# Norm-square scratch rebuilt as eight shared buffers, with token-norm sums moved to GpSimd and finer argument slots

A Trainium2 kernel in raw Bass for eight cores, reviewed for correctness before it was run.

## The reference

~~~python
import numpy as np
import jax
import jax.numpy as jnp
def _softmax(x, axis=-1):
    return jax.nn.softmax(x, axis=axis)
def _gelu(x):
    return jax.nn.gelu(x, approximate=True)
def _silu(x):
    return jax.nn.silu(x)
def _sigmoid(x):
    return jax.nn.sigmoid(x)
def _layernorm(x, axis=-1, eps=1e-5):
    m = jnp.mean(x, axis=axis, keepdims=True)
    v = jnp.var(x, axis=axis, keepdims=True)
    return (x - m) / jnp.sqrt(v + eps)
def _scatter_add(tgt, idx, src, axis=0):
    return tgt.at[idx].add(src)
def _segment_sum(src, seg, n):
    return jax.ops.segment_sum(src, seg, n)
kernel_name = 'mk_seq_postln_d1_jaxref_1024_9d717e'
def setup_inputs(seed: int = 0):
    np.random.seed(seed)
    _w = jnp.asarray
    def _L0_attn_setup():
        import jax, jax.numpy as jnp
        import numpy as np
        import math
        NUM_RFS = 1024
        DIM = 1024
        OUT_DIM = 1024
        B, S = (4, 2048)
        def _rfs(xw, ab, AB, gs):
            dot_products = jnp.einsum('...d,rd->...r', xw, ab[:, None] * gs)
            correction = (0.5 * jnp.sum(xw * xw, axis=-1))[..., None] * (ab * ab)
            return 1.0 / math.sqrt(NUM_RFS) * AB * jnp.exp(dot_products - correction)
        key = jax.random.key(seed)
        k1, k2, k3, k4 = jax.random.split(key, 4)
        x = jax.random.normal(k1, (B, S, DIM), dtype=jnp.float32) * 0.03
        input_weights = jax.random.normal(k2, (OUT_DIM, DIM), dtype=jnp.float32) * 0.03
        xis = jax.random.uniform(k3, (NUM_RFS,), dtype=jnp.float32) * 0.5
        proj_matrix = jax.random.normal(k4, (NUM_RFS, DIM), dtype=jnp.float32)
        return {'x': x, 'input_weights': input_weights, 'xis': xis, 'proj_matrix': proj_matrix}
    _L0_attn_in = _L0_attn_setup()
    def _L0_ffn_setup():
        import jax, jax.numpy as jnp
        import numpy as np
        DIM = 1024
        HIDDEN = 3072
        SCALE = 1.0 / 127.0
        def _dequant(w_int, dtype):
            return w_int.astype(dtype) * jnp.asarray(SCALE, dtype)
        key = jax.random.key(seed)
        k_x, k_g, k_u, k_d = jax.random.split(key, 4)
        x = jax.random.normal(k_x, (4, 2048, DIM), dtype=jnp.float32)
        w_gate = jax.random.randint(k_g, (HIDDEN, DIM), -127, 128, dtype=jnp.int32)
        w_up = jax.random.randint(k_u, (HIDDEN, DIM), -127, 128, dtype=jnp.int32)
        w_down = jax.random.randint(k_d, (DIM, HIDDEN), -127, 128, dtype=jnp.int32)
        return {'x': x, 'w_gate': w_gate, 'w_up': w_up, 'w_down': w_down}
    _L0_ffn_in = _L0_ffn_setup()
    _d = {
        "L0_attn_x": _L0_attn_in["x"],
        "L0_attn_input_weights": _L0_attn_in["input_weights"],
        "L0_attn_xis": _L0_attn_in["xis"],
        "L0_attn_proj_matrix": _L0_attn_in["proj_matrix"],
        "L0_ffn_w_gate": _L0_ffn_in["w_gate"],
        "L0_ffn_w_up": _L0_ffn_in["w_up"],
        "L0_ffn_w_down": _L0_ffn_in["w_down"],
    }
    _x0 = _d["L0_attn_x"]
    _d["L0_attn_x"] = jax.random.normal(jax.random.fold_in(jax.random.key(seed), 1), (2, 8192, 1024), dtype=_x0.dtype)
    del _x0
    return _d
def reference(L0_attn_x, L0_attn_input_weights, L0_attn_xis, L0_attn_proj_matrix, L0_ffn_w_gate, L0_ffn_w_up, L0_ffn_w_down):
    def _L0_attn_ref(x, input_weights, xis, proj_matrix):
        import jax, jax.numpy as jnp
        import numpy as np
        import math
        NUM_RFS = 1024
        DIM = 1024
        OUT_DIM = 1024
        B, S = (4, 2048)
        def _rfs(xw, ab, AB, gs):
            dot_products = jnp.einsum('...d,rd->...r', xw, ab[:, None] * gs)
            correction = (0.5 * jnp.sum(xw * xw, axis=-1))[..., None] * (ab * ab)
            return 1.0 / math.sqrt(NUM_RFS) * AB * jnp.exp(dot_products - correction)
        ab = xis
        AB = jnp.exp(xis)
        weights = _rfs(input_weights, ab, AB, proj_matrix)
        feats = _rfs(x, ab, AB, proj_matrix)
        return jnp.einsum('bsr,or->bso', feats, weights)
    def _L0_ffn_ref(x, w_gate, w_up, w_down):
        import jax, jax.numpy as jnp
        import numpy as np
        DIM = 1024
        HIDDEN = 3072
        SCALE = 1.0 / 127.0
        def _dequant(w_int, dtype):
            return w_int.astype(dtype) * jnp.asarray(SCALE, dtype)
        wg = _dequant(w_gate, x.dtype)
        wu = _dequant(w_up, x.dtype)
        wd = _dequant(w_down, x.dtype)
        gate = jnp.einsum('bsd,hd->bsh', x, wg)
        up = jnp.einsum('bsd,hd->bsh', x, wu)
        h = jax.nn.silu(gate) * up
        return jnp.einsum('bsh,dh->bsd', h, wd)
    x = L0_attn_x
    x = _layernorm(x + _L0_attn_ref(x, L0_attn_input_weights, L0_attn_xis, L0_attn_proj_matrix), axis=-1)
    x = _layernorm(x + _L0_ffn_ref(x, L0_ffn_w_gate, L0_ffn_w_up, L0_ffn_w_down), axis=-1)
    return x
~~~

## The kernel before

This version passed the check below.

~~~python
import math
import numpy as np
import ml_dtypes
import concourse.bass as bass
import concourse.mybir as mybir
from concourse.bass_utils import run_bass_kernel_spmd
F32 = mybir.dt.float32
BF16 = mybir.dt.bfloat16
I8 = mybir.dt.int8
AF = mybir.ActivationFunctionType
OP = mybir.AluOpType
NCORES = 8
D = 1024
H = 3072
T = 2048
TILE = 512
NT = T // TILE
NM = T // 128
DK = D // 128
RC = D // 128
HC = H // 128
LN32 = math.log(32.0)
KB = 1024
SBUF0 = 16512
ENGINES = ("sync", "gpsimd", "vector", "scalar", "tensor")
class Prog:
    def __init__(self, nc):
        self.nc = nc
        self.q = {e: [] for e in ENGINES}
        self.sem = {}
        self.count = {}
        self.waited = {}
    def counter(self, name):
        if name not in self.sem:
            self.sem[name] = self.nc.alloc_semaphore(name)
            self.count[name] = 0
        return self.sem[name]
    def wait(self, eng, *tokens):
        for tok in tokens:
            if tok is None:
                continue
            name, val = tok
            if self.waited.get((eng, name), 0) >= val:
                continue
            self.waited[eng, name] = val
            self.q[eng].append(lambda e, h=self.sem[name], v=val: e.wait_ge(h, v))
    def run(self, eng, fn, *tokens):
        self.wait(eng, *tokens)
        self.q[eng].append(fn)
    def mark(self, eng, fn, *tokens, by=1, name=None):
        self.wait(eng, *tokens)
        name = name or "s_" + eng
        h = self.counter(name)
        self.count[name] += by
        self.q[eng].append(lambda e: fn(e).then_inc(h, by))
        return name, self.count[name]
    def dma(self, eng, name, dst, src, *tokens):
        return self.mark(eng, lambda e: e.dma_start(dst, src), *tokens, by=16, name=name)
def build_nc():
    nc = bass.Bass("TRN2", target_bir_lowering=False)
    xfm_h = nc.dram_tensor("xfm", [128, NT * 4096], F32, kind="ExternalInput")
    xtok_h = nc.dram_tensor("xtok", [T, D], F32, kind="ExternalInput")
    projT_h = nc.dram_tensor("projT", [128, 8192], F32, kind="ExternalInput")
    iwT_h = nc.dram_tensor("iwT", [128, 8192], F32, kind="ExternalInput")
    wgu_h = nc.dram_tensor("wgu", [128, HC * 2048], I8, kind="ExternalInput")
    wd_h = nc.dram_tensor("wd", [128, HC * 1024], I8, kind="ExternalInput")
    xisc_h = nc.dram_tensor("xisc", [128, DK], F32, kind="ExternalInput")
    out_h = nc.dram_tensor("out", [T, D], F32, kind="ExternalOutput")
    p = Prog(nc)
    def at(name, kb, cols, dt):
        return nc.alloc_sbuf_tensor_at(name, [128, cols], dt, offset=SBUF0 + int(kb * KB))
    ident = at("ident", 0, 128, BF16)
    identsrc = at("identsrc", 0.25, 128, BF16)
    ones32 = at("ones32", 0.5, 128, F32)
    xisc = at("xisc_sb", 1, DK, F32)
    biasx = at("biasx", 1.0625, DK, F32)
    lnst = at("lnst", 1.125, 8 * 8, F32)
    proj = at("proj", 2, 8192, BF16)
    iw = at("iw", 18, 8192, BF16)
    x1k = at("x1k", 2, NM * 1024, BF16)
    xf = at("xf", 34, NT * 4096, BF16)
    x1t = at("x1t", 34, NT * 4096, BF16)
    wt = at("wt", 66, 8192, BF16)
    fe = at("fe", 82, NT * 4096, BF16)
    hact = at("hact", 66, HC * 1024, BF16)
    xtok = at("xtok_sb", 114, 4 * 1024, F32)
    z1 = at("z1", 130, 3 * 1024, F32)
    sbc = at("sbc", 142, 2 * 512, F32)
    swbc = at("swbc", 146, 1024, F32)
    sq = at("sq", 150, 2 * 1024, F32)
    acc = at("acc", 158, 1024, F32)
    arg = at("arg", 162, 2 * 1024, F32)
    junk = at("junk", 170, 1024, BF16)
    sqw = at("sqw", 114, 7 * 1024, F32)
    wdb = at("wdb", 114, HC * 1024, BF16)
    z2 = at("z2", 162, 2 * 1024, F32)
    NRING = 4
    ring = at("ring", 174, NRING * 4096, BF16)
    P = nc.alloc_psum_tensor("P", [128, 8 * 512], F32)
    def bank(b, n=1):
        return P[:, b * 512:(b + n) * 512]
    freed = {b: None for b in range(8)}
    t_xis = p.dma("sync", "ld_xis", xisc[:, :], xisc_h[:, :])
    t_src = p.mark("vector", lambda e: e.memset(identsrc[:, :], 1.0))
    t_ones = p.mark("vector", lambda e: e.memset(ones32[:, :], 1.0))
    t_bias = p.mark("vector", lambda e: e.tensor_scalar_add(biasx[:, :], xisc[:, :], -LN32), t_xis)
    def load(name, dst, src, *tokens):
        return p.dma("gpsimd", name, dst, src, *tokens)
    ld_x, ld_pj, ld_iw = {}, {}, {}
    def load_x(t, k):
        o = t * 4096 + k * 1024
        ld_x[t, k] = load(f"ld_x{t}{k}", xf[:, o:o + 1024], xfm_h[:, o:o + 1024])
    def load_pj(g, k):
        o = g * 4096 + k * 1024
        ld_pj[g, k] = load(f"ld_pj{g}{k}", proj[:, o:o + 1024], projT_h[:, o:o + 1024])
    for k in range(4):
        load_x(0, k)
        load_pj(0, k)
    t_ident = p.mark("gpsimd", lambda e: e.affine_select(
        ident[:, :], identsrc[:, :], [[-1, 128]], OP.is_equal, 0.0, base=0, channel_multiplier=1), t_src)
    for k in range(4):
        load_pj(1, k)
    for t in (1, 2, 3):
        for k in range(4):
            load_x(t, k)
    for k in range(4):
        ld_iw[k] = load(f"ld_iw{k}", iw[:, k * 2048:(k + 1) * 2048], iwT_h[:, k * 2048:(k + 1) * 2048])
    ld_ring = {}
    def load_ring(n, *tokens):
        s = n % NRING
        c = n % (HC // 2)
        ld_ring[n] = load(f"ld_ring{s}", ring[:, s * 4096:(s + 1) * 4096],
                          wgu_h[:, c * 4096:(c + 1) * 4096], *tokens)
    for n in range(NRING):
        load_ring(n)
    ld_xt = {}
    z1_read = {}
    def load_xt(i):
        s = i % 4
        first = (ld_iw[3], t_accw) if i == 0 else ()
        ld_xt[i] = p.dma("sync", f"ld_xt{s}", xtok[:, s * 1024:(s + 1) * 1024],
                         xtok_h[i * 128:(i + 1) * 128, :], *first, z1_read.get(i - 4))
    sq_used = {}
    sq_n = [0]
    acc_done = [None]
    def square_sum(t):
        last = None
        for k in range(4):
            n = sq_n[0]
            sq_n[0] += 1
            s = n % 2
            if k == 0:
                buf = acc[:, :]
                busy = acc_done[0]
            else:
                buf = sq[:, s * 1024:(s + 1) * 1024]
                busy = sq_used.get(s)
            o = t * 4096 + k * 1024
            t_sq = p.mark("scalar", lambda e, buf=buf, o=o: e.activation(
                buf, xf[:, o:o + 1024], AF.Square), ld_x[t, k], busy)
            if k == 0:
                last = t_sq
            else:
                last = p.mark("vector", lambda e, buf=buf: e.tensor_tensor(
                    acc[:, :], acc[:, :], buf, OP.add), t_sq, last)
                sq_used[s] = last
        return last
    def square_sum_w():
        buf = lambda k: swbc[:, :] if k == 0 else sqw[:, (k - 1) * 1024:k * 1024]
        t_sq = [p.mark("scalar", lambda e, k=k: e.activation(
            buf(k), iw[:, k * 1024:(k + 1) * 1024], AF.Square), ld_iw[k // 2]) for k in range(8)]
        lo, hi = t_sq[0], t_sq[4]
        for k in range(1, 4):
            lo = p.mark("gpsimd", lambda e, k=k: e.tensor_tensor(buf(0), buf(0), buf(k), OP.add), t_sq[k], lo)
        for k in range(5, 8):
            hi = p.mark("vector", lambda e, k=k: e.tensor_tensor(buf(4), buf(4), buf(k), OP.add), t_sq[k], hi)
        return p.mark("vector", lambda e: e.tensor_tensor(buf(0), buf(0), buf(4), OP.add), lo, hi)
    s_ready = {}
    def norm_x(t):
        t_acc = square_sum(t)
        return p.mark("vector", lambda e: e.tensor_tensor(
            acc[:, 0:512], acc[:, 0:512], acc[:, 512:1024], OP.add), t_acc)
    sbc_used = {}
    def norm_x_mm(t, t_acc, b):
        t_mm = p.mark("tensor", lambda e: e.matmul(
            bank(b), ones32[:, :], acc[:, 0:512], start=True, stop=True), t_acc, t_ones, freed[b])
        acc_done[0] = t_mm
        o = (t % 2) * 512
        s_ready[t] = p.mark("scalar", lambda e: e.activation(
            sbc[:, o:o + 512], bank(b), AF.Copy, scale=-0.5), t_mm, sbc_used.get(t - 2))
        freed[b] = s_ready[t]
    unit = [0]
    arg_used = {}
    arg_n = [0]
    t_exp = {}
    def evict_exp(ps, sb, t_s, rc, width, out, t_mm):
        s = arg_n[0] % 2
        arg_n[0] += 1
        a = arg[:, s * 1024:s * 1024 + width]
        t_arg = p.mark("vector", lambda e: e.scalar_tensor_tensor(
            a, sb, xisc[:, rc:rc + 1], ps, OP.mult, OP.add), t_mm, t_s, t_xis, arg_used.get(s))
        t_out = p.mark("scalar", lambda e: e.activation(
            out, a, AF.Exp, bias=biasx[:, rc:rc + 1], scale=xisc[:, rc:rc + 1]), t_arg, t_bias)
        arg_used[s] = t_out
        return t_arg, t_out
    def feat_mm(rc, dk, t, b, g):
        lhsT = proj[:, g * 4096 + dk * 512 + (rc % 4) * 128:g * 4096 + dk * 512 + (rc % 4) * 128 + 128]
        rhs = xf[:, t * 4096 + dk * 512:t * 4096 + (dk + 1) * 512]
        fn = lambda e: e.matmul(bank(b), lhsT, rhs, start=(dk == 0), stop=(dk == DK - 1))
        w = (ld_x[t, dk // 2], ld_pj[g, dk // 2], freed[b] if dk == 0 else None)
        if dk == DK - 1:
            return p.mark("tensor", fn, *w)
        p.run("tensor", fn, *w)
        return None
    def feat_unit(t, g, mid=None):
        b0 = 4 * (unit[0] % 2)
        unit[0] += 1
        toks = {}
        for dk in range(DK):
            if dk == 6 and mid is not None:
                mid((b0 + 7) % 8)
            for j in range(4):
                toks[j] = feat_mm(4 * g + j, dk, t, b0 + j, g)
        return b0, toks
    def feat_evict(t, g, b0, toks):
        for j in range(4):
            rc = 4 * g + j
            o = (t % 2) * 512
            freed[b0 + j], t_exp[t, rc] = evict_exp(
                bank(b0 + j), sbc[:, o:o + 512], s_ready[t], rc, 512,
                fe[:, t * 4096 + rc * 512:t * 4096 + (rc + 1) * 512], toks[j])
            sbc_used[t] = freed[b0 + j]
    t_wexp = {}
    def w_mm(rc, dk, oh, b):
        lhsT = proj[:, (rc // 4) * 4096 + dk * 512 + (rc % 4) * 128:(rc // 4) * 4096 + dk * 512 + (rc % 4) * 128 + 128]
        rhs = iw[:, dk * 1024 + oh * 512:dk * 1024 + (oh + 1) * 512]
        fn = lambda e: e.matmul(bank(b), lhsT, rhs, start=(dk == 0), stop=(dk == DK - 1))
        w = (ld_iw[dk // 2], freed[b] if dk == 0 else None)
        if dk == DK - 1:
            return p.mark("tensor", fn, *w)
        p.run("tensor", fn, *w)
        return None
    def w_unit(n, mid=None):
        b0 = 4 * (unit[0] % 2)
        unit[0] += 1
        toks = {}
        for dk in range(DK):
            for j in range(2):
                for oh in range(2):
                    toks[j] = w_mm(2 * n + j, dk, oh, b0 + 2 * j + oh)
        if mid is not None:
            mid((b0 + 4) % 8 + 2)
        return b0, toks
    sw_ready = [None]
    def w_evict(n, b0, toks):
        for j in range(2):
            rc = 2 * n + j
            t_arg, t_wexp[rc] = evict_exp(bank(b0 + 2 * j, 2), swbc[:, :], sw_ready[0], rc, 1024,
                                          wt[:, rc * 1024:(rc + 1) * 1024], toks[j])
            freed[b0 + 2 * j] = freed[b0 + 2 * j + 1] = t_arg
    def norm_w_mm(t_acc):
        def mid(b):
            for h in range(2):
                t_mm = p.mark("tensor", lambda e, h=h: e.matmul(
                    bank(b + h), ones32[:, :], swbc[:, h * 512:(h + 1) * 512], start=True, stop=True),
                    t_acc, freed[b + h])
            sw_ready[0] = p.mark("scalar", lambda e: e.activation(
                swbc[:, :], bank(b, 2), AF.Copy, scale=-0.5), t_mm)
            freed[b] = freed[b + 1] = sw_ready[0]
        return mid
    t_acc = norm_x(0)
    u = feat_unit(0, 0)
    norm_x_mm(0, t_acc, 7)
    feat_evict(0, 0, *u)
    u = feat_unit(0, 1)
    feat_evict(0, 1, *u)
    t_acc = norm_x(1)
    u = feat_unit(1, 0, mid=lambda b: norm_x_mm(1, t_acc, b))
    feat_evict(1, 0, *u)
    t_acc2 = norm_x(2)
    u = feat_unit(1, 1)
    feat_evict(1, 1, *u)
    u = feat_unit(2, 0, mid=lambda b: norm_x_mm(2, t_acc2, b))
    feat_evict(2, 0, *u)
    t_acc3 = norm_x(3)
    u = feat_unit(2, 1)
    feat_evict(2, 1, *u)
    u = feat_unit(3, 0, mid=lambda b: norm_x_mm(3, t_acc3, b))
    t_accw = square_sum_w()
    feat_evict(3, 0, *u)
    for n in range(4):
        u = w_unit(n, mid=norm_w_mm(t_accw) if n == 0 else None)
        w_evict(n, *u)
    u = feat_unit(3, 1)
    feat_evict(3, 1, *u)
    t_mm1 = ("s_tensor", p.count["s_tensor"])
    ln_done = {}
    def ln_stats(n, z, t_z):
        c = 8 * (n % 8)
        col = lambda j: lnst[:, c + j:c + j + 1]
        t_m = p.mark("vector", lambda e: e.tensor_scalar_mul(col(1), col(0), -1.0 / D), t_z)
        t_m2 = p.mark("vector", lambda e: e.scalar_tensor_tensor(
            col(2), col(1), -1.0, col(1), OP.mult, OP.mult), t_m)
        t_v = p.mark("vector", lambda e: e.tensor_scalar_add(col(3), col(2), 1e-5), t_m2)
        t_s = p.mark("scalar", lambda e: e.activation(junk[:, :], z, AF.Square, accum_out=col(4)), t_z)
        t_l = p.mark("scalar", lambda e: e.activation(
            col(5), col(4), AF.Ln, bias=col(3), scale=1.0 / D), t_v, t_s)
        t_r = p.mark("scalar", lambda e: e.activation(col(6), col(5), AF.Exp, scale=-0.5), t_l)
        return col(1), col(6), t_r
    def attn_mm(i, oh, rc, b):
        t, m = divmod(i, 4)
        lhsT = fe[:, t * 4096 + rc * 512 + m * 128:t * 4096 + rc * 512 + (m + 1) * 128]
        rhs = wt[:, rc * 1024 + oh * 512:rc * 1024 + (oh + 1) * 512]
        fn = lambda e: e.matmul(bank(b), lhsT, rhs, start=(rc == 0), stop=(rc == RC - 1))
        w = (t_exp[t, rc], t_wexp[rc], freed[b] if rc == 0 else None)
        if rc == RC - 1 and oh == 1:
            return p.mark("tensor", fn, *w)
        p.run("tensor", fn, *w)
        return None
    ln1 = {}
    def attn(i):
        b0 = 2 * (i % 3)
        for rc in range(RC):
            for oh in range(2):
                tok = attn_mm(i, oh, rc, b0 + oh)
        load_xt(i)
        s = i % 3
        z = z1[:, s * 1024:(s + 1) * 1024]
        xt = xtok[:, (i % 4) * 1024:(i % 4 + 1) * 1024]
        c = 8 * (i % 8)
        t_z = p.mark("vector", lambda e: e.scalar_tensor_tensor(
            z, bank(b0, 2), 1.0, xt, OP.mult, OP.add, accum_out=lnst[:, c:c + 1]),
            tok, ld_xt[i], ln1.get(i - 3))
        freed[b0] = freed[b0 + 1] = t_z
        z1_read[i] = t_z
        negm, rstd, t_r = ln_stats(i, z, t_z)
        o = i * 1024
        ln1[i] = p.mark("vector", lambda e: e.tensor_scalar(
            x1k[:, o:o + 1024], z, negm, rstd, OP.add, OP.mult), t_r, t_mm1)
    t_x1t = {}
    def turn(i):
        t, m = divmod(i, 4)
        b = 6 + i % 2
        pt = bank(b).bitcast(BF16)
        for dk in range(DK):
            fn = lambda e, dk=dk: e.transpose(
                pt[:, dk * 128:(dk + 1) * 128], x1k[:, i * 1024 + dk * 128:i * 1024 + (dk + 1) * 128], ident[:, :])
            if dk == DK - 1:
                tok = p.mark("tensor", fn)
            else:
                p.run("tensor", fn, ln1[i], t_ident, freed[b] if dk == 0 else None)
        dst = x1t[:, t * 4096:(t + 1) * 4096].rearrange("p (dk n) -> p dk n", dk=DK)[:, :, m * 128:(m + 1) * 128]
        src = pt.rearrange("p (dk n) -> p dk n", dk=DK)
        t_x1t[i] = freed[b] = p.mark("scalar", lambda e: e.activation(dst, src, AF.Copy), tok, t_mm1)
    for i in range(NM):
        attn(i)
        if i >= 2:
            turn(i - 2)
    ld_wd = {}
    ring_free = {}
    t_h = {}
    def ffn_mm(n, w, j, hc, dk, b, pss):
        s = n % NRING
        o = s * 4096 + (hc % 2) * 2048 + w * 1024 + dk * 128
        t = 2 * pss + j
        lhsT = ring[:, o:o + 128]
        rhs = x1t[:, t * 4096 + dk * 512:t * 4096 + (dk + 1) * 512]
        fn = lambda e: e.matmul(bank(b), lhsT, rhs, start=(dk == 0), stop=(dk == DK - 1))
        w = (ld_ring[n], t_x1t[4 * t + 3], freed[b] if dk == 0 else None)
        if dk == DK - 1:
            return p.mark("tensor", fn, *w)
        p.run("tensor", fn, *w)
        return None
    def ffn_hc(pss, hc):
        n = pss * (HC // 2) + hc // 2
        b0 = 4 * ((hc + 1) % 2)
        toks = {}
        for w in range(2):
            for j in range(2):
                for dk in range(DK):
                    toks[w, j] = ffn_mm(n, w, j, hc, dk, b0 + 2 * w + j, pss)
        if hc % 2 == 1:
            ring_free[n] = toks[1, 1]
            if n + NRING < HC:
                load_ring(n + NRING, toks[1, 1])
        for j in range(2):
            o = hc * 1024 + j * 512
            h = hact[:, o:o + 512]
            freed[b0 + j] = p.mark("scalar", lambda e, j=j, h=h: e.activation(
                h, bank(b0 + j), AF.Silu, scale=1.0 / 127.0), toks[0, j])
            t_h[pss, hc] = freed[b0 + 2 + j] = p.mark("vector", lambda e, j=j, h=h: e.scalar_tensor_tensor(
                h, bank(b0 + 2 + j), 1.0 / 16129.0, h, OP.mult, OP.mult), toks[1, j], freed[b0 + j])
    st_out = {}
    ln2 = {}
    def down_mm(m, hc, oh, b, pss):
        lhsT = hact[:, hc * 1024 + m * 128:hc * 1024 + (m + 1) * 128]
        rhs = wdb[:, hc * 1024 + oh * 512:hc * 1024 + (oh + 1) * 512]
        fn = lambda e: e.matmul(bank(b), lhsT, rhs, start=(hc == 0), stop=(hc == HC - 1))
        w = (t_h[pss, hc], ld_wd[hc // 8], freed[b] if hc == 0 else None)
        if hc == HC - 1 and oh == 1:
            return p.mark("tensor", fn, *w)
        p.run("tensor", fn, *w)
        return None
    def down(pss, m):
        i = 8 * pss + m
        b0 = 2 * (i % 4)
        for hc in range(HC):
            for oh in range(2):
                tok = down_mm(m, hc, oh, b0 + oh, pss)
        s = i % 2
        z = z2[:, s * 1024:(s + 1) * 1024]
        c = 8 * (i % 8)
        t_z = p.mark("vector", lambda e: e.scalar_tensor_tensor(
            z, bank(b0, 2), 1.0, x1k[:, i * 1024:(i + 1) * 1024], OP.mult, OP.add, accum_out=lnst[:, c:c + 1]),
            tok, st_out.get(i - 2))
        freed[b0] = freed[b0 + 1] = t_z
        negm, rstd, t_r = ln_stats(i, z, t_z)
        ln2[i] = p.mark("vector", lambda e: e.tensor_scalar(z, z, negm, rstd, OP.add, OP.mult), t_r)
        st_out[i] = p.dma("sync", f"st{s}", out_h[i * 128:(i + 1) * 128, :], z, ln2[i])
    for pss in range(2):
        for hc in range(HC):
            ffn_hc(pss, hc)
            if pss == 0 and hc == 0:
                turn(NM - 2)
            if pss == 0 and hc == 1:
                turn(NM - 1)
                for k in range(3):
                    ld_wd[k] = load(f"ld_wd{k}", wdb[:, k * 8192:(k + 1) * 8192],
                                    wd_h[:, k * 8192:(k + 1) * 8192], ln1[NM - 1])
        for m in range(8):
            down(pss, m)
    p.wait("sync", *[st_out[i] for i in range(NM - 2, NM)])
    with nc.Block() as block:
        @block.sync
        def _(e):
            for f in p.q["sync"]:
                f(e)
        @block.gpsimd
        def _(e):
            for f in p.q["gpsimd"]:
                f(e)
        @block.vector
        def _(e):
            for f in p.q["vector"]:
                f(e)
        @block.scalar
        def _(e):
            for f in p.q["scalar"]:
                f(e)
        @block.tensor
        def _(e):
            for f in p.q["tensor"]:
                f(e)
    return nc
_NC_CACHE = None
def _get_nc():
    global _NC_CACHE
    if _NC_CACHE is None:
        _NC_CACHE = build_nc()
    return _NC_CACHE
def kernel(L0_attn_x, L0_attn_input_weights, L0_attn_xis, L0_attn_proj_matrix,
           L0_ffn_w_gate, L0_ffn_w_up, L0_ffn_w_down):
    x = np.asarray(L0_attn_x, dtype=np.float32)
    iw = np.asarray(L0_attn_input_weights, dtype=np.float32)
    xis = np.asarray(L0_attn_xis, dtype=np.float32)
    proj = np.asarray(L0_attn_proj_matrix, dtype=np.float32)
    wg = np.asarray(L0_ffn_w_gate, dtype=np.int32)
    wu = np.asarray(L0_ffn_w_up, dtype=np.int32)
    wd = np.asarray(L0_ffn_w_down, dtype=np.int32)
    def pack(mT, nchunk):
        f = mT.shape[1]
        return np.ascontiguousarray(
            mT.reshape(nchunk, 128, f).transpose(1, 0, 2).reshape(128, nchunk * f))
    xr = x.reshape(16384, D)
    xfmT = xr.T
    projT = np.ascontiguousarray(
        proj.T.reshape(DK, 128, 2, 512).transpose(1, 2, 0, 3).reshape(128, 8192))
    iwT = pack(np.ascontiguousarray(iw.T), DK)
    gu = np.stack([wg.astype(np.int8).reshape(HC, 128, DK, 128), wu.astype(np.int8).reshape(HC, 128, DK, 128)])
    wgu = np.ascontiguousarray(gu.transpose(4, 1, 0, 3, 2).reshape(128, HC * 2048))
    wdT = pack(np.ascontiguousarray(wd.T.astype(np.int8)), HC)
    xisc = np.ascontiguousarray(xis.reshape(DK, 128).T)
    in_maps = []
    for c in range(NCORES):
        xfc = xfmT[:, c * T:(c + 1) * T].reshape(DK, 128, NT, TILE)
        xfc = np.ascontiguousarray(
            xfc.transpose(1, 2, 0, 3).reshape(128, NT * 4096))
        in_maps.append(dict(
            xfm=xfc, xtok=np.ascontiguousarray(xr[c * T:(c + 1) * T]),
            projT=projT, iwT=iwT, wgu=wgu, wd=wdT, xisc=xisc))
    nc = _get_nc()
    res = run_bass_kernel_spmd(nc, in_maps, core_ids=list(range(NCORES)))
    out = np.concatenate([res.results[c]["out"] for c in range(NCORES)], axis=0)
    return out.reshape(2, 8192, D)
~~~

## The change

The change gives the squared-norm computation of both the tokens and the input weights one set of eight 4 KiB buffers, `sqb(0)` to `sqb(7)`, with even token tiles using the first four and odd tiles the last four. The per-tile additions move from the vector engine to GpSimd. The final fold of two column halves becomes an accumulating pair of ones-matmuls, so the vector engine is left free to evict feature banks. The exponent argument buffer is also cut into four 512-column slots so that more evictions can be in flight.

~~~diff
--- before.py
+++ after.py
@@ -86,13 +86,12 @@
     xtok = at("xtok_sb", 114, 4 * 1024, F32)
     z1 = at("z1", 130, 3 * 1024, F32)
     sbc = at("sbc", 142, 2 * 512, F32)
     swbc = at("swbc", 146, 1024, F32)
-    sq = at("sq", 150, 2 * 1024, F32)
-    acc = at("acc", 158, 1024, F32)
+    sq7 = at("sq7", 150, 1024, F32)
     arg = at("arg", 162, 2 * 1024, F32)
     junk = at("junk", 170, 1024, BF16)
-    sqw = at("sqw", 114, 7 * 1024, F32)
+    sq = at("sq", 114, 7 * 1024, F32)
     wdb = at("wdb", 114, HC * 1024, BF16)
     z2 = at("z2", 162, 2 * 1024, F32)
     NRING = 4
     ring = at("ring", 174, NRING * 4096, BF16)
@@ -139,53 +138,40 @@
         s = i % 4
         first = (ld_iw[3], t_accw) if i == 0 else ()
         ld_xt[i] = p.dma("sync", f"ld_xt{s}", xtok[:, s * 1024:(s + 1) * 1024],
                          xtok_h[i * 128:(i + 1) * 128, :], *first, z1_read.get(i - 4))
-    sq_used = {}
-    sq_n = [0]
-    acc_done = [None]
+    def sqb(k):
+        return sq[:, k * 1024:(k + 1) * 1024] if k < 7 else sq7[:, :]
+    sq_read = {}
     def square_sum(t):
-        last = None
-        for k in range(4):
-            n = sq_n[0]
-            sq_n[0] += 1
-            s = n % 2
-            if k == 0:
-                buf = acc[:, :]
-                busy = acc_done[0]
-            else:
-                buf = sq[:, s * 1024:(s + 1) * 1024]
-                busy = sq_used.get(s)
-            o = t * 4096 + k * 1024
-            t_sq = p.mark("scalar", lambda e, buf=buf, o=o: e.activation(
-                buf, xf[:, o:o + 1024], AF.Square), ld_x[t, k], busy)
-            if k == 0:
-                last = t_sq
-            else:
-                last = p.mark("vector", lambda e, buf=buf: e.tensor_tensor(
-                    acc[:, :], acc[:, :], buf, OP.add), t_sq, last)
-                sq_used[s] = last
+        k0 = 4 * (t % 2)
+        o = t * 4096
+        t_sq = [p.mark("scalar", lambda e, k=k: e.activation(
+            sqb(k0 + k), xf[:, o + k * 1024:o + (k + 1) * 1024], AF.Square),
+            ld_x[t, k], sq_read.get(t - 2)) for k in range(4)]
+        last = t_sq[0]
+        for k in range(1, 4):
+            last = p.mark("gpsimd", lambda e, k=k: e.tensor_tensor(
+                sqb(k0), sqb(k0), sqb(k0 + k), OP.add), t_sq[k], last)
         return last
     def square_sum_w():
-        buf = lambda k: swbc[:, :] if k == 0 else sqw[:, (k - 1) * 1024:k * 1024]
         t_sq = [p.mark("scalar", lambda e, k=k: e.activation(
-            buf(k), iw[:, k * 1024:(k + 1) * 1024], AF.Square), ld_iw[k // 2]) for k in range(8)]
+            sqb(k), iw[:, k * 1024:(k + 1) * 1024], AF.Square),
+            ld_iw[k // 2], sq_read[2 + k // 4]) for k in range(8)]
         lo, hi = t_sq[0], t_sq[4]
         for k in range(1, 4):
-            lo = p.mark("gpsimd", lambda e, k=k: e.tensor_tensor(buf(0), buf(0), buf(k), OP.add), t_sq[k], lo)
+            lo = p.mark("gpsimd", lambda e, k=k: e.tensor_tensor(sqb(0), sqb(0), sqb(k), OP.add), t_sq[k], lo)
         for k in range(5, 8):
-            hi = p.mark("vector", lambda e, k=k: e.tensor_tensor(buf(4), buf(4), buf(k), OP.add), t_sq[k], hi)
-        return p.mark("vector", lambda e: e.tensor_tensor(buf(0), buf(0), buf(4), OP.add), lo, hi)
+            hi = p.mark("vector", lambda e, k=k: e.tensor_tensor(sqb(4), sqb(4), sqb(k), OP.add), t_sq[k], hi)
+        return p.mark("vector", lambda e: e.tensor_tensor(sqb(0), sqb(0), sqb(4), OP.add), lo, hi)
     s_ready = {}
-    def norm_x(t):
-        t_acc = square_sum(t)
-        return p.mark("vector", lambda e: e.tensor_tensor(
-            acc[:, 0:512], acc[:, 0:512], acc[:, 512:1024], OP.add), t_acc)
     sbc_used = {}
     def norm_x_mm(t, t_acc, b):
-        t_mm = p.mark("tensor", lambda e: e.matmul(
-            bank(b), ones32[:, :], acc[:, 0:512], start=True, stop=True), t_acc, t_ones, freed[b])
-        acc_done[0] = t_mm
+        for h in range(2):
+            t_mm = p.mark("tensor", lambda e, h=h: e.matmul(
+                bank(b), ones32[:, :], sqb(4 * (t % 2))[:, h * 512:(h + 1) * 512],
+                start=(h == 0), stop=(h == 1)), t_acc, t_ones, freed[b])
+        sq_read[t] = t_mm
         o = (t % 2) * 512
         s_ready[t] = p.mark("scalar", lambda e: e.activation(
             sbc[:, o:o + 512], bank(b), AF.Copy, scale=-0.5), t_mm, sbc_used.get(t - 2))
         freed[b] = s_ready[t]
@@ -193,16 +179,17 @@
     arg_used = {}
     arg_n = [0]
     t_exp = {}
     def evict_exp(ps, sb, t_s, rc, width, out, t_mm):
-        s = arg_n[0] % 2
-        arg_n[0] += 1
-        a = arg[:, s * 1024:s * 1024 + width]
+        halves = width // 512
+        s = arg_n[0] % 4
+        arg_n[0] += halves
+        a = arg[:, s * 512:s * 512 + width]
         t_arg = p.mark("vector", lambda e: e.scalar_tensor_tensor(
-            a, sb, xisc[:, rc:rc + 1], ps, OP.mult, OP.add), t_mm, t_s, t_xis, arg_used.get(s))
+            a, sb, xisc[:, rc:rc + 1], ps, OP.mult, OP.add), t_mm, t_s, t_xis, arg_used.get(s), arg_used.get(s + halves - 1))
         t_out = p.mark("scalar", lambda e: e.activation(
             out, a, AF.Exp, bias=biasx[:, rc:rc + 1], scale=xisc[:, rc:rc + 1]), t_arg, t_bias)
-        arg_used[s] = t_out
+        arg_used[s] = arg_used[s + halves - 1] = t_out
         return t_arg, t_out
     def feat_mm(rc, dk, t, b, g):
         lhsT = proj[:, g * 4096 + dk * 512 + (rc % 4) * 128:g * 4096 + dk * 512 + (rc % 4) * 128 + 128]
         rhs = xf[:, t * 4096 + dk * 512:t * 4096 + (dk + 1) * 512]
@@ -261,29 +248,30 @@
     def norm_w_mm(t_acc):
         def mid(b):
             for h in range(2):
                 t_mm = p.mark("tensor", lambda e, h=h: e.matmul(
-                    bank(b + h), ones32[:, :], swbc[:, h * 512:(h + 1) * 512], start=True, stop=True),
+                    bank(b + h), ones32[:, :], sqb(0)[:, h * 512:(h + 1) * 512], start=True, stop=True),
                     t_acc, freed[b + h])
             sw_ready[0] = p.mark("scalar", lambda e: e.activation(
                 swbc[:, :], bank(b, 2), AF.Copy, scale=-0.5), t_mm)
             freed[b] = freed[b + 1] = sw_ready[0]
         return mid
-    t_acc = norm_x(0)
+    t_acc = square_sum(0)
     u = feat_unit(0, 0)
     norm_x_mm(0, t_acc, 7)
     feat_evict(0, 0, *u)
     u = feat_unit(0, 1)
     feat_evict(0, 1, *u)
-    t_acc = norm_x(1)
-    u = feat_unit(1, 0, mid=lambda b: norm_x_mm(1, t_acc, b))
+    t_acc = square_sum(1)
+    u = feat_unit(1, 0)
+    norm_x_mm(1, t_acc, (u[0] + 7) % 8)
     feat_evict(1, 0, *u)
-    t_acc2 = norm_x(2)
+    t_acc2 = square_sum(2)
     u = feat_unit(1, 1)
     feat_evict(1, 1, *u)
     u = feat_unit(2, 0, mid=lambda b: norm_x_mm(2, t_acc2, b))
     feat_evict(2, 0, *u)
-    t_acc3 = norm_x(3)
+    t_acc3 = square_sum(3)
     u = feat_unit(2, 1)
     feat_evict(2, 1, *u)
     u = feat_unit(3, 0, mid=lambda b: norm_x_mm(3, t_acc3, b))
     t_accw = square_sum_w()
~~~

## The check

The check is the build for the chip, then a run in the instruction-level simulator with its race detector on. The run must end, and the outputs must be finite and agree with the reference within bounds. The ways it can end:

A. it passes
B. a data race: two accesses to the same memory (SBUF, PSUM or DRAM) that nothing orders, a PSUM bank conflict among them
C. a semaphore race: a wait that different increments can meet, or an increment or clear that is not ordered with a wait and can change what the wait sees
D. deadlock or hang: instructions wait on each other for ever, whether the build finds the cycle, the simulator stops, or the run times out
E. NaN or inf turns up in an output or on the way
F. wrong values: finite, but they differ from the reference by more than the check allows
G. a read of memory that was never written or still holds another tile's data, or an access out of bounds
H. the build refuses the kernel: no space, an operand or instruction that the hardware rules do not allow, or a check of the builder such as low-precision accumulation
I. the chip stops the program with an error

## The review, before the run

**Memory map.** `sq` covers KB 114–142, so `sqb(0)` to `sqb(6)` start at 114, 118, 122, 126, 130, 134 and 138. `sq7` is 150–154. `xtok` covers 114–130 in four slots, and `z1` covers 130–142. Slot 0 of `xtok` is therefore exactly `sqb(0)`.

**`sqb` across token tiles: safe.**
- Tile t uses `k0 = 4 * (t % 2)`, and its squares wait on `sq_read.get(t - 2)`, the second norm matmul of the tile that last used those buffers.
- That matmul waited on the GpSimd sum, so the GpSimd reads and writes are ordered transitively.
- `sq_read[0]` to `sq_read[3]` are all set in the trace before they are looked up, including `sq_read[2 + k // 4]` in `square_sum_w`.

**Norm matmuls: safe.**
- The pair uses `start=(h == 0), stop=(h == 1)` on one bank, and sums the two column halves that the vector add used to fold.
- Tiles 0 to 3 all use bank 7. The token in `freed[7]` comes from the previous eviction (none for tile 0), and `s_ready[t]` then replaces it.

**`arg` slots: safe.**
- Seven feature units of four evictions precede the weight units, so `arg_n` is 28 and 28 % 4 = 0.
- The 1024-wide evictions take slots 0 and 2. They wait on `arg_used.get(s)` and `arg_used.get(s + halves - 1)`, which are both halves.
- After eight of them the count is 44, again aligned. The largest end column is 2048.

**Deadlock: none found.**
- The GpSimd adds sit behind loads that need no wait, plus one `affine_select` that waits for `t_src`.
- `t_accw` precedes the evictions of unit (3,0) on vector. It depends only on squares, which depend on the token norm matmuls already issued.
- `norm_w_mm` uses banks 2 and 3, freed by those evictions.

**Semaphores: safe.** Each engine increments its own counter in order. DMA names and counts are unchanged.

**`sqb(0)` in the weight norm: least trust.**
- Before the change the weight sum ended in `swbc` (146–150), which lies outside `xtok`. `sqw` held only partial squares, whose last reader was the instruction behind `t_accw`.
- Now the last add writes `sqb(0)`, and the tensor engine reads it in `bank(b + h), ones32[:, :], sqb(0)[:, h * 512:(h + 1) * 512]`.
- `load_xt(0)` is guarded only by `first = (ld_iw[3], t_accw) if i == 0 else ()`. It writes `xtok[:, 0:1024]`, the same bytes.
- `t_accw` marks that the sum was produced. It says nothing about the two matmuls having read it.
- The sync queue holds only `ld_xis` before this load, so the DMA starts as soon as `t_accw` fires.
- The matmuls also wait for `t_accw`. They then need the whole of `w_unit(0)`, 32 matmuls, and `freed[2]`, `freed[3]` from vector evictions queued after `t_accw`.
- No wait leads from the matmul to the sync queue before the DMA. The write and the reads are unordered and close in time: the load is 512 KiB, and the matmuls trail `t_accw` by at least four vector evictions.
- If the load wins, the norms become sums of raw tokens, so wrong values would follow. The race detector should report the conflict first.

**Other overlaps: safe.**
- `xtok` slots 1–3 overlay `sqb(1..3)`, whose last readers are the GpSimd adds behind `t_accw`.
- `z1` is written by vector after `t_accw`, behind `ld_xt[i]` as well.
- `wdb` waits for `ln1[NM - 1]`.

**Shapes, dtypes, numerics.** The norm-square scratch is fp32, GpSimd touches only SBUF, and every buffer is written before it is read.

A safe guard for `load_xt(0)` would wait on the second `norm_w_mm` matmul or on `sw_ready[0]`.

Chances: A 4%, B 89%, C 1%, D 1%, E 1%, F 2%, G 1%, H 1%, I 0%.

Forecast: B

## The result

The version failed with a data race.

~~~text
RaceCondition: Single-core race (core 0)
READ(sq_64) without proper synchronization with prior op WRITE(xtok_sb_57) that updates ld_xt0 to 16, but this READ only waited on ld_xt0 >= 0. The prior op is SDMA packets on HWDGE queue of SP (qSPDynamicHW) engines 0,1,2,3,4,5,6,7,8,9,10,11,12,13,14,15 (#1 on engine 0).
Prior Instruction I-74 :  SP DMACopy out=[dt.float32@xtok_sb_57_set:[[4096, 128], [1, 1024]]] in=[dt.float32@xtok_set:[[1024, 128], [1, 1024]]] queue=qSPDynamicHW mode=Copy oob_is_err=True cce_op=AluOpType.bypass single_packet=False ant_dge_precooked=True  update:S[ld_xt0]+=16
Current Instruction I-1919 :  PE Matmult out=[dt.float32@P_set+1024:[[4096, 128], [1, 512]]] in=[dt.float32@sq_64_set:[[7168, 128], [1, 512]], dt.float32@ones32_45_set:[[128, 128], [1, 128]]] start_tensor_calc=True stop_tensor_calc=True tile_size=(128, 128) tile_position=(0, 0)  update:S[s_tensor]++1
~~~

## The repair

A later version passed the same check. Against the failing version:

~~~diff
--- before.py
+++ after.py
@@ -136,7 +136,7 @@
     z1_read = {}
     def load_xt(i):
         s = i % 4
-        first = (ld_iw[3], t_accw) if i == 0 else ()
+        first = (ld_iw[3], sw_ready[0]) if i == 0 else ()
         ld_xt[i] = p.dma("sync", f"ld_xt{s}", xtok[:, s * 1024:(s + 1) * 1024],
                          xtok_h[i * 128:(i + 1) * 128, :], *first, z1_read.get(i - 4))
     def sqb(k):
@@ -150,7 +150,7 @@
             ld_x[t, k], sq_read.get(t - 2)) for k in range(4)]
         last = t_sq[0]
         for k in range(1, 4):
-            last = p.mark("gpsimd", lambda e, k=k: e.tensor_tensor(
+            last = p.mark("vector" if t == 0 else "gpsimd", lambda e, k=k: e.tensor_tensor(
                 sqb(k0), sqb(k0), sqb(k0 + k), OP.add), t_sq[k], last)
         return last
     def square_sum_w():
~~~

## Which parts matter

Each of these was run through the same check:

- only the part of the repair at lines 139 to 139 (from `first = (ld_iw[3], t_accw) if i == 0 else ()`) of the failing version: passed the check
- only the part of the repair at lines 153 to 153 (from `last = p.mark("gpsimd", lambda e, k=k: e.tensor_tensor(`) of the failing version: failed with a data race, as before

## Why

**The shared bytes.** `sq = at("sq", 114, 7 * 1024, F32)` and `xtok = at("xtok_sb", 114, 4 * 1024, F32)` start at the same offset. `sqb(0)` and slot 0 of `xtok` are therefore the same 4 KiB in each partition.

Before the change the same region was already shared through `sqw`. It held only squares and partial sums, whose last reader was the vector add that raises `t_accw`. The weight sum itself ended in `swbc`, at KB 146, outside `xtok`. Guarding the first token load with `t_accw` was then enough.

**What changed.** `square_sum_w` now leaves its sum in `sqb(0)`, and `norm_w_mm` reads it from there. The region gained a later reader, the two ones-matmuls on the tensor engine. The guard stayed as it was: `first = (ld_iw[3], t_accw) if i == 0 else ()`.

**Tying the message to the code.**
- The prior write goes to `xtok_sb_57_set` at offset 0 and raises `S[ld_xt0]`. Its source also starts at offset 0, so it is `load_xt(0)`.
- Seven feature units come before the first weight unit. That unit is number 7 counting from 0, so `b0` is 4 and `mid((b0 + 4) % 8 + 2)` passes bank 2.
- Bank 2 starts at column 2 * 512 = 1024, which is `P_set+1024`. The operand is `sq_64_set` from column 0, 512 wide, with both start and stop set. This is the `h` = 0 matmul of `norm_w_mm`.

**The order of events.** The final add writes `sqb(0)` and raises `t_accw`. Two parties wait for it.
- The sync queue has only the `xisc` load ahead of `load_xt(0)`. `ld_iw[3]` is already implied by the squares, so the load may go at once.
- The tensor engine also waits for `freed[2]`. That token comes from the third eviction of feature unit (3,0), which the vector queue holds after the `t_accw` add.

Nothing leads from the matmuls to the sync queue before that load, and the tensor queue never waits on `ld_xt0`. The detector says so: the read "only waited on ld_xt0 >= 0". It lists the load as the prior operation, which agrees with the load being free to go first.

**What removes it.** The repair changes the guard to `first = (ld_iw[3], sw_ready[0]) if i == 0 else ()`. `sw_ready[0]` is the scalar copy that waits for the `h` = 1 matmul. The matmuls complete in order, so both reads have finished by then.

The token is already set when the guard is traced, because `attn(0)` calls `load_xt(0)` after `w_unit(0)`. `t_accw` is still covered through the matmuls. Loads 1 to 3 carry no wait of their own, and stay behind this guard in the sync queue.

This is a real ordering of the reads before the write, so it cures the fault. Run alone, this line passed.

**What does not.** The `"vector" if t == 0 else "gpsimd"` line only chooses the engine for the first tile's sums. Run alone, it failed with a data race as before, so it has no part in the cure.

**Not settled.** The report does not show whether the load's bytes had landed when the matmul read, nor what the outputs would have been. Waiting on the `h` = 1 matmul instead of `sw_ready[0]` should also do; not run.

## On a chip

It could do harm on a chip: if the token load landed before the matmuls read, raw tokens would take the place of the summed weight squares and the output could be wrong without an error. The Trainium skill, "Trainium Architecture — The Big Picture", says that engines synchronise only through semaphores and that unsynchronised access to the same memory is a real hazard. How often the load would win on silicon is not shown.

## The review in hindsight

The review forecast B and named the pair that the tool reported. The deciding step was to ask what the guard token proves: "`t_accw` marks that the sum was produced. It says nothing about the two matmuls having read it." Of the two guards it proposed, `sw_ready[0]` is the one the repair uses.

Its account of the delay is loose in two places. It says the matmuls "then need the whole of `w_unit(0)`, 32 matmuls". Those come earlier in the tensor queue, but they wait for `ld_iw` and for banks 4 to 7. The banks 4 to 6 come free through evictions queued before `t_accw`, and bank 7 through a scalar copy, so the 32 matmuls need not follow `t_accw` at all.

It also says the matmuls trail by "at least four vector evictions". That holds for `h` = 1 in bank 3. The reported `h` = 0 matmul uses bank 2 and needs only three. Neither slip touches the missing order.

## What to carry to other kernels

When a result moves into a buffer that shares its address with another tensor, list the last readers of those bytes again, engine by engine, and check that the next writer is ordered after each of them. A token that marks the value as produced does not order a later write after the value's consumer. Unchanged guard lines deserve a second look in such a change, since their meaning depends on where the data lives.
